# A change to a kernel

A Trainium2 kernel in raw Bass. Each change is traced through the code before it is run; then its result is given, and at the end why.

## The inputs

From the reference program:

~~~python
kernel_name = 'mk_prb_d2_jaxref_r4_e6f30c'
~~~

The reference program's inputs, by name, type and shape:

~~~text
L0_attn_x: float32 [8, 512, 256]
L0_attn_Wq: float32 [256, 1024]
L0_attn_bq: float32 [1024]
L0_attn_Wk: float32 [256, 1024]
L0_attn_bk: float32 [1024]
L0_attn_Wv: float32 [256, 1024]
L0_attn_bv: float32 [1024]
L0_attn_Wo: float32 [1024, 256]
L0_attn_bo: float32 [256]
L0_ffn_weight_int8: int8 [256, 256]
L0_ffn_weight_scale: float32 [256, 1]
L0_ffn_bias: float32 [256]
L1_attn_compare_left: float32 [256, 64]
L1_attn_compare_right: float32 [256, 64]
L1_attn_threshold: float32 [1]
L1_attn_gate_bias: float32 [1]
L1_ffn_W_r: float32 [256, 256]
L1_ffn_W_k: float32 [256, 256]
L1_ffn_W_v: float32 [256, 256]
L1_ffn_mu_r: float32 [256]
L1_ffn_mu_k: float32 [256]
~~~

## The kernel

This version passes the check below. Parts that the changes do not touch are left out, as marked.

~~~python
import concourse.bass as bass
from concourse import mybir
from contextlib import ExitStack
NB = 8
SQ = 512
D = 256
H = 16
L = 64
P = 128
NT = SQ // P
KT = D // P
NP = H // 2
# ... lines 13 to 15 left out
AHEAD = 5
# ... lines 17 to 21 left out
TOFF = [sum(P * (NT - a) for a in range(j)) for j in range(NT + 1)]
# ... lines 23 to 25 left out
HL = L // 2
C_QK = 0
C_V = C_QK + KT * NP * D
C_O = C_V + KT * H * L
C_LR = C_O + NP * D
C_WR = C_LR + KT * 4 * L
# ... lines 32 to 35 left out
def build(nc, x_d, weights_d, w8_d, bqk_d, vec_d, thr_d, gate_d, tab_d, out_d):
    f32, f16, bf16 = mybir.dt.float32, mybir.dt.float16, mybir.dt.bfloat16
# ... lines 38 to 45 left out
    with ctx:
        def sb(name, shape, dt):
            return ctx.enter_context(nc.sbuf_tensor(name, shape, dt))
        def sem(name):
            return ctx.enter_context(nc.semaphore(name))
        x_sb = sb("x_sb", [P, NB * NT, D], f32)
        xs = [[sb(f"xs{c}{u}", [P, KT, SQ], f16) for c in "hl"] for u in range(2)]
        wh = sb("wh", [P, C_END], f16)
        wl = sb("wl", [P, C_END], f16)
# ... lines 55 to 71 left out
        thr = sb("thr", [P, 1], f32)
        gate = sb("gate", [P, 1], f32)
        amax = sb("amax", [P, NB], f32)
        wmax = sb("wmax", [P, NG], f32)
        wall = sb("wall", [P, NG], f32)
        sc = sb("sc", [P, NG], f32)
        inv = sb("inv", [P, NG], f32)
        bvs = sb("bvs", [P, NP], f32)
        xmax1 = sb("xmax1", [P, 1], f32)
        xscale = sb("xscale", [P, 1], f32)
        rscale = sb("rscale", [P, 1], f32)
        sc_vo = sb("sc_vo", [P, 1], f32)
        sc_c = sb("sc_c", [P, 1], f32)
        thr_c = sb("thr_c", [P, 1], f32)
        sc_hr = sb("sc_hr", [P, 1], f32)
        sc_hv = sb("sc_hv", [P, 1], f32)
        omu = sb("omu", [P, 4], f32)
        ARENA = 112 * 1024 // 4
        arena = sb("arena", [P, ARENA], f32)
        def carver():
            at = [0]
            def carve(cols, dt=f32):
                words = (cols * (4 if dt == f32 else 2) + 3) // 4
                a = arena[:, at[0]:at[0] + words]
                at[0] += words
                assert at[0] <= ARENA, at[0]
                return a if dt == f32 else a.bitcast(dt)
            return carve
        scr = nc.dram_tensor("scr", (2, 2, 4, P, SQ), f16).ap()
        mscr = nc.dram_tensor("mscr", (3, 5, P), f32).ap()
        xscr = nc.dram_tensor("xscr", (NB, 2, P, KT, SQ), f16).ap()
        banks = [ctx.enter_context(nc.psum_tensor(f"bank{i}", [P, 512], f32)) for i in range(8)]
        carve = carver()
        t_ec, t_es, t_oc, t_os = (carve(SQ) for _ in range(4))
        r_e, r_o = (carve(SQ) for _ in range(2))
        hi_e, hi_o, lo_e, lo_o = (carve(SQ, f16) for _ in range(4))
        qs = [carve(4 * SQ, f16).rearrange("p (h s) -> p h s", h=4) for _ in range(2)]
        kd = [carve(4 * SQ, f16).rearrange("p (h s) -> p h s", h=4) for _ in range(2)]
        kz = [carve(4 * SQ, f16).rearrange("p (h s) -> p h s", h=4) for _ in range(2)]
        vf = carve(NT * P).rearrange("p (t c) -> p t c", t=NT)
        pr_all = carve(4 * OFF[NT])
# ... lines 113 to 118 stand in the diff
        otl = otl_all.bitcast(f16).rearrange("p (n s) -> p n s", n=NO)
        xqf_all = carve(KT * SQ)
        xqf = xqf_all.rearrange("p (k s) -> p k s", k=KT)
        xq_all = carve(KT * SQ, bf16)
        xq = xq_all.rearrange("p (k s) -> p k s", k=KT)
        fft = carve(2 * D)
        wst_qk = pr_all[:, 0:C_V]
        tabraw = ptf_all[:, 0:2 * SQ].rearrange("p (a s) -> p a s", a=2)
        w8st = ptf_all[:, 2 * SQ:2 * SQ + 2 * KT * D].bitcast(i32)
        wst_v = oth_all[:, 0:C_O - C_V]
        wst_r = carve(C_LR - C_O)
        xn1 = [a[:, C_O - C_V:].rearrange("p (t d) -> p t d", t=NT) for a in (oth_all, otl_all)]
        diag = otl_all[:, 0:4 * P].rearrange("p (a c) -> p a c", a=4)
        def columns_of(a):
            return [a.bitcast(f16)[:, i * KT * SQ:(i + 1) * KT * SQ].rearrange("p (k s) -> p k s", k=KT) for i in range(2)]
        def columns(b):
            if b < 2:
                return [t[:] for t in xs[b]]
            if b == NB - 2:
                return [t.bitcast(f16).rearrange("p (k s) -> p k s", k=KT) for t in (fft, xq_all)]
            return columns_of(oth_all[:, C_O - C_V:] if b == NB - 1 else xqf_all)
        nm = sb("nm", [P, 4, NT], f32)
        sm = sb("sm", [P, 4, NT], f32)
        rc = sb("rc", [P, 4, NT], f32)
        carve = carver()
        xn3 = carve(NT * D).rearrange("p (t d) -> p t d", t=NT)
        xn3h = [carve(NT * D, f16).rearrange("p (t d) -> p t d", t=NT) for _ in range(2)]
        xn3l = [carve(NT * D, f16).rearrange("p (t d) -> p t d", t=NT) for _ in range(2)]
        xf3 = carve(KT * (SQ + 1)).rearrange("p (k s) -> p k s", k=KT)
        xt3h = carve(KT * SQ, f16).rearrange("p (k s) -> p k s", k=KT)
        xt3l = carve(KT * SQ, f16).rearrange("p (k s) -> p k s", k=KT)
        ls3 = carve(SQ, f16)
        rh3 = carve(SQ, f16)
        rl3 = carve(SQ, f16)
        mixt = carve(4 * SQ).rearrange("p (a s) -> p a s", a=4)
        mix = carve(4 * SQ).rearrange("p (a s) -> p a s", a=4)
        mixh = carve(4 * SQ, f16).rearrange("p (a s) -> p a s", a=4)
        mixl = carve(4 * SQ, f16).rearrange("p (a s) -> p a s", a=4)
        pt3h = carve(NT * SQ, f16).rearrange("p (j s) -> p j s", j=NT)
        pt3l = carve(NT * SQ, f16).rearrange("p (j s) -> p j s", j=NT)
        rg = [carve(KT * SQ).rearrange("p (k s) -> p k s", k=KT) for _ in range(2)]
        kr = carve(KT * SQ).rearrange("p (k s) -> p k s", k=KT)
        kk = carve(KT * SQ).rearrange("p (k s) -> p k s", k=KT)
        kkh = carve(KT * SQ, f16).rearrange("p (k s) -> p k s", k=KT)
        kkl = carve(KT * SQ, f16).rearrange("p (k s) -> p k s", k=KT)
# ... lines 164 to 197 left out
        spread_in = sem("spread_in")
        wt_mm = sem("wt_mm")
        gdiag_done = sem("gdiag_done")
        wall_done = sem("wall_done")
        dset = sem("dset")
        qk_hi = sem("qk_hi")
        qk_lo = sem("qk_lo")
        wv_hi = sem("wv_hi")
        wv_lo = sem("wv_lo")
        wo_hi = sem("wo_hi")
        wo_lo = sem("wo_lo")
        wr_hi = sem("wr_hi")
        wr_lo = sem("wr_lo")
        w8_done = sem("w8_done")
        xm_done = sem("xm_done")
        setup_done = sem("setup_done")
        tab_done = sem("tab_done")
        xq_step = sem("xq_step")
        xq_done = sem("xq_done")
        kz_zero = sem("kz_zero")
        e_mm = sem("e_mm")
        o_mm = sem("o_mm")
        te_done = sem("te_done")
        to_done = sem("to_done")
        r0_done = sem("r0_done")
        r1_done = sem("r1_done")
        hie_done = sem("hie_done")
        hio_done = sem("hio_done")
        loe_done = sem("loe_done")
        loo_done = sem("loo_done")
        hie_sent = sem("hie_sent")
        hio_sent = sem("hio_sent")
        loe_sent = sem("loe_sent")
        loo_sent = sem("loo_sent")
        q_in = [sem(f"q_in{u}") for u in range(2)]
        k_in = [sem(f"k_in{u}") for u in range(2)]
        v_mm = sem("v_mm")
        vf_done = sem("vf_done")
        s_done = sem("s_done")
        max_done = sem("max_done")
        exp_done = sem("exp_done")
# ... lines 239 to 244 stand in the diff
        otl_done = sem("otl_done")
        f_mm = sem("f_mm")
        f_done = sem("f_done")
        fb_done = sem("fb_done")
        fx_done = sem("fx_done")
        wo_mm = sem("wo_mm")
        x1_done = sem("x1_done")
        dve_passed = sem("dve_passed")
        pool_passed = sem("pool_passed")
        xn3_done = sem("xn3_done")
        xn3h_done = sem("xn3h_done")
        xn3l_done = sem("xn3l_done")
        tr3_mm = sem("tr3_mm")
        xf3_done = sem("xf3_done")
        xt3h_done = sem("xt3h_done")
        xt3l_done = sem("xt3l_done")
        lr_mm = sem("lr_mm")
        lrh_done = sem("lrh_done")
        lrl_done = sem("lrl_done")
        mixt_done = sem("mixt_done")
        mix_done = sem("mix_done")
        mixh_done = sem("mixh_done")
        mixl_done = sem("mixl_done")
        c_mm = sem("c_mm")
        nb3_step = sem("nb3_step")
        nb3_done = sem("nb3_done")
        exp3_done = sem("exp3_done")
        pm3_done = sem("pm3_done")
        norm3_done = sem("norm3_done")
        pt3_mm = sem("pt3_mm")
        pt3h_done = sem("pt3h_done")
        pt3l_done = sem("pt3l_done")
        av3_mm = sem("av3_mm")
        r_mm = sem("r_mm")
        k_mm = sem("k_mm")
        vv_mm = sem("vv_mm")
        er_done = sem("er_done")
        st3_step = sem("st3_step")
        kr_done = sem("kr_done")
        kk_done = sem("kk_done")
        kkh_done = sem("kkh_done")
# ... lines 286 to 293 left out
        def absent(n):
            return not 0 <= n < NR
        def shared_copies(n):
            return 0 <= n < NB
        def after(engine, s, count):
            if not isinstance(count, int) or count > 0:
                engine.wait_ge(s, count)
# ... lines 301 to 315 left out
        def staged(g):
            if g in (G_Q, G_K):
                return wst_qk.rearrange("p (a q c) -> p a q c", q=4, c=L)[:, :, PAIR[g], :]
# ... lines 319 to 323 left out
        def halves(g):
            a = g - G_Q
            for e in range(2):
                for pp in range(2):
                    src = wst_qk.rearrange("p (kq x) -> p kq x", x=8 * L)[:, :, pp * 4 * L:(pp + 1) * 4 * L]
                    src = src.rearrange("p kq (c i) -> p kq c i", i=L)[:, :, PAIR[g], e * HL:(e + 1) * HL]
                    at = (2 * a + e) * P + pp * L
                    yield src, [w[:, C_QK:C_V].rearrange("p (kq x) -> p kq x", x=8 * L)[:, :, at:at + L]
                                .rearrange("p kq (s i) -> p kq s i", s=2) for w in (wh, wl)]
        def wgroup(w, g):
            if g in (G_Q, G_K):
                return w[:, C_QK:C_V].rearrange("p (a q c) -> p a q c", q=4, c=L)[:, :, PAIR[g], :]
# ... lines 336 to 341 left out
        pj, wo, sx, sy, sz, pt0, pt1, ob = banks
        def two_rows(a):
            return a[:].unsqueeze(1).broadcast_to([P, 2, D])
        def o_bank(f):
            return wo if f < AHEAD else pj
# ... lines 347 to 359 left out
        def _(sp):
# ... lines 361 to 398 left out
            def move_queries(quad, par):
                f = 2 * quad
                after(sp, q_in[par], 64 * (quad // 2))
# ... lines 402 to 405 left out
                after(sp, s_done, 12 * (quad - 1))
                for piece, sent in enumerate((hie_sent, hio_sent, loe_sent, loo_sent)):
# ... lines 408 to 410 left out
            def move_keys(quad, par):
                f = 2 * quad + 1
                after(sp, k_in[par], 96 * (quad // 2))
# ... lines 414 to 417 left out
                after(sp, s_done, 12 * (quad - 1))
                sp.wait_ge(kz_zero, 2)
                for piece, sent in enumerate((hie_sent, hio_sent, loe_sent, loo_sent)):
# ... lines 421 to 423 left out
                    if piece < 2:
                        sp.dma_start(kd[par][at:at + HL], rows).then_inc(k_in[par], 16)
                        sp.dma_start(kd[par][L + at:L + at + HL], rows).then_inc(k_in[par], 16)
# ... lines 427 to 462 left out
        def _(pool):
# ... lines 464 to 476 left out
            for g, by, dsts in ((G_Q, L ** -0.5, (cosq, sinq)), (G_K, 1.0, (cosk, sink))):
                for a, dst in enumerate(dsts):
                    last = pool.tensor_scalar(dst[:], tabraw[:, a], sc[:, g:g + 1], by, ALU.mult, ALU.mult)
                last.then_inc(tab_done, 1)
            def rotate(f):
# ... lines 482 to 485 left out
                after(pool, loe_done, f)
                pool.tensor_tensor(r_e, t_ec, t_os, ALU.subtract).then_inc(r0_done, 1)
                after(pool, loo_done, f)
                pool.tensor_tensor(r_o, t_es, t_oc, ALU.add).then_inc(r1_done, 1)
            def low_e(f):
# ... lines 491 to 493 left out
                after(pool, loe_sent, 16 * f)
                pool.tensor_tensor(lo_e, r_e, hi_e, ALU.subtract).then_inc(loe_done, 1)
            def low_o(f):
# ... lines 497 to 499 left out
                after(pool, loo_sent, 16 * f)
                pool.tensor_tensor(lo_o, r_o, hi_o, ALU.subtract).then_inc(loo_done, 1)
            def normalise(n, h, par):
                if absent(n):
# ... lines 504 to 521 left out
            def ring(n):
                b, r = n // NP - 1, n % NP
                normalise(n, 1, n % 2)
                rotate(n + AHEAD - 1)
                low_e(n + AHEAD - 1)
                low_o(n + AHEAD - 1)
# ... lines 528 to 532 left out
            for n in range(-AHEAD, NR):
# ... lines 534 to 537 left out
            def rows_low(n, par):
# ... lines 539 to 541 left out
                pool.tensor_tensor(xn3l[par], xn3, xn3h[par], ALU.subtract).then_inc(xn3l_done, 1)
# ... lines 543 to 549 left out
            def mix_low(n, a):
# ... lines 551 to 553 left out
                pool.tensor_tensor(mixl[:, a, :], mix[:, a, :], mixh[:, a, :], ALU.subtract).then_inc(mixl_done, 1)
# ... lines 555 to 560 left out
            def key_low(n, k):
# ... lines 562 to 564 left out
                pool.tensor_tensor(kkl[:, k, :], kk[:, k, :], kkh[:, k, :], ALU.subtract).then_inc(kkl_done, 1)
# ... lines 566 to 588 left out
        def _(act):
            act.wait_ge(consts, 6)
            act.activation(nm3[:, 0, 0:1], ident[:, 0:1], ACT.Exp)
            def columns_high(b, k):
# ... lines 593 to 598 left out
                act.activation(columns(b)[0][:, k], src[:], ACT.Copy).then_inc(xth_done, 1)
            def normal_rows(b):
                act.wait_ge(roots_done, 2)
                after(act, amax_done, b - 1)
                after(act, xt1_done, KT * (b - 1))
                for c in range(NT):
                    t = b * NT + c
                    last = act.activation(xn1[b % 2][:, c, :], x_sb[:, t, :], ACT.Identity, bias=nbx[:, t:t + 1], scale=nw3[:, 0, t:t + 1])
                last.then_inc(xn1_done, 1)
            def weights_high(g, done):
                act.activation(wgroup(wh, g), staged(g), ACT.Copy, scale=inv[:, g:g + 1]).then_inc(done, 1)
            act.wait_ge(rows_mm, 1)
            act.activation(fbow[:], ob[:, 0:D], ACT.Copy)
            act.activation(wsxw[:], ob[:, D:2 * D], ACT.Copy).then_inc(fb_done, 1)
            for k in range(KT):
                columns_high(0, k)
            act.wait_ge(setup_done, 1)
            for g in (G_Q, G_K):
                for src, (high, low) in halves(g):
                    act.activation(high, src, ACT.Copy, scale=inv[:, g:g + 1]).then_inc(qk_hi, 1)
            def later_weights(n):
                if n == 1 - AHEAD:
                    act.wait_ge(c_loaded, 16 * 3)
                    act.activation(w8[:], w8st.rearrange("p (k c w) -> p k c w", k=KT, w=2)[:, :, :, 0], ACT.Copy).then_inc(w8_done, 1)
                elif n == 3 - AHEAD:
                    act.wait_ge(setup_done, 2)
                    weights_high(G_V, wv_hi)
                elif n == 5:
                    act.wait_ge(setup_done, 3)
                    weights_high(G_O, wo_hi)
                elif 12 <= n < 12 + NG - G_L:
                    act.wait_ge(setup_done, 4)
                    weights_high(G_L + n - 12, wr_hi)
            def high_e(f):
                if no_phase(f):
                    return
                act.wait_ge(r0_done, f + 1)
                after(act, hie_sent, 16 * f)
                act.activation(hi_e, r_e, ACT.Copy).then_inc(hie_done, 1)
            def high_o(f):
                if no_phase(f):
                    return
                act.wait_ge(r1_done, f + 1)
                after(act, hio_sent, 16 * f)
                act.activation(hi_o, r_o, ACT.Copy).then_inc(hio_done, 1)
            def v_whole(n):
# ... lines 645 to 651 stand in the diff
                slot = 2 * par + h
                for i in tiles:
                    act.wait_ge(max_done, 4 * (2 * n + h) + {1: 1, 0: 3, 2: 3, 3: 4}[i])
                    act.activation(pr[slot][:, OFF[i]:OFF[i + 1]], s_tile[i], ACT.Exp, bias=nm[:, slot, i:i + 1],
                                   accum_out=sm[:, slot, i:i + 1]).then_inc(exp_done, 1)
            def pt_whole(n, j, h=0):
# ... lines 658 to 663 stand in the diff
                    return
                act.wait_ge(av_done, n + 1)
                after(act, wo_mm, freed(n))
                if n == NP:
                    act.wait_ge(x_sent[1], 32 * (NB // 2 - 1))
                act.activation(oth[:, n % NO], ob[:], ACT.Identity, bias=bvs[:, n % NP:n % NP + 1]).then_inc(oth_done, 1)
            def ring(n):
                e, o = (n + 1) % 2, n % 2
                out_high(n - 1)
                exps(n + 1, 0, e, (1,))
                v_whole(n)
                pt_whole(n, 0)
                high_e(n + AHEAD - 1)
# ... lines 677 to 684 stand in the diff
                if 1 <= n < NB:
                    columns_high(n, 1)
                pt_whole(n, 2)
                if shared_copies(n):
                    pt_whole(n, 2, 1)
                exps(n + 1, 1, e, (1, 0, 2))
                pt_whole(n, 3)
                exps(n + 1, 1, e, (3,))
                later_weights(n)
                if 0 <= n < NB - 1:
                    normal_rows(n + 1)
            for n in range(-AHEAD, NR + 1):
                ring(n)
            def rows_high(n, par):
                if absent3(n):
                    return
                act.wait_ge(xn3_done, made(1, n))
                act.wait_ge(av3_mm, made(4, n - 2, 3))
                act.activation(xn3h[par], xn3, ACT.Copy).then_inc(xn3h_done, 1)
            def xt_high(n, k):
                if absent3(n):
                    return
                act.wait_ge(tr3_mm, made(2, n, k))
                act.wait_ge(lr_mm, made(2, n - 1, 1))
                act.activation(xt3h[:, k, :], banks[2 + k][:], ACT.Copy).then_inc(xt3h_done, 1)
            def xt_whole(n, k):
                if absent3(n):
                    return
                act.wait_ge(mix_done, made(4, n - 1, k + 2))
                act.activation(xf3[:, k, 1:SQ + 1], banks[2 + k][:], ACT.Copy).then_inc(xf3_done, 1)
            def side_high(n, s):
                if absent3(n):
                    return
                act.wait_ge(lr_mm, made(2, n, s))
                act.wait_ge(c_mm, made(4, n - 1, 3))
                act.activation((ls3, rh3)[s], banks[2 + s][:], ACT.Copy).then_inc(lrh_done, 1)
            def exp3(n, i, par):
                if absent3(n):
                    return
                act.wait_ge(nb3_done, made(2, n, i // 2))
                act.wait_ge(pt3_mm, made(4, n - 2, 3))
                act.activation(pr3[:, par, i, :], banks[2 + i % 2][:], ACT.Exp, bias=nb3[:, par, i:i + 1], scale=sc_c[:, 0:1],
                               accum_out=sm3[:, par, i:i + 1]).then_inc(exp3_done, 1)
            def pt3_high(n, j):
# ... lines 729 to 732 left out
                act.activation(pt3h[:, j, :], banks[j % 2][:], ACT.Copy).then_inc(pt3h_done, 1)
            def mix_high(n, a):
# ... lines 735 to 738 left out
                act.activation(mixh[:, a, :], mix[:, a, :], ACT.Copy).then_inc(mixh_done, 1)
# ... lines 740 to 756 left out
            def key_high(n, k):
# ... lines 758 to 761 left out
                act.activation(kkh[:, k, :], kk[:, k, :], ACT.Copy).then_inc(kkh_done, 1)
# ... lines 763 to 797 left out
        def _(dve):
# ... lines 799 to 835 left out
            def normal_rows(b, out, done):
                for c in range(NT):
                    last = dve.tensor_scalar(out[:, c, :], x_sb[:, b * NT + c, :],
                                             mv3[:, b * NT + c, 0:1], nw3[:, 0, b * NT + c:b * NT + c + 1],
                                             ALU.subtract, ALU.mult)
# ... lines 841 to 852 left out
            def columns_low(b, k):
                dve.wait_ge(xth_done, KT * b + k + 1)
                src = banks[2 + k] if b == 0 else wo
                dve.tensor_tensor(columns(b)[1][:, k], src[:], columns(b)[0][:, k], ALU.subtract).then_inc(xtl_done, 1)
# ... lines 857 to 859 left out
            def over_partitions(count, turn):
                dve.wait_ge(wt_mm, turn + 1)
                link(dset, dve.tensor_reduce(gmax[0:count], ob[0:count, 0:P], AX.X, ALU.max))
                dve.tensor_scalar(gdiag[0:count, 0:count], ident[0:count, 0:count], gmax[0:count, 0:1], None,
                                  ALU.mult).then_inc(gdiag_done, 1)
            def weight_scale(groups, turn):
                count = groups.stop - groups.start
                if turn < 2:
                    dve.wait_ge(wall_done, turn + 1)
                    link(dset, dve.tensor_scalar(wall[:, groups], ob[:, P:P + count], 2.0 ** -60, None, ALU.max))
# ... lines 870 to 876 left out
            def weights_low(g, hi, done):
                dve.wait_ge(*hi)
                dve.scalar_tensor_tensor(out=wgroup(wl, g), in0=staged(g), scalar=inv[:, g:g + 1], in1=wgroup(wh, g),
                                         op0=ALU.mult, op1=ALU.subtract).then_inc(done, 1)
            def pairs_low(g, e):
                for i, (src, (high, low)) in enumerate(halves(g)):
                    if i // 2 == e:
                        dve.wait_ge(qk_hi, 4 * (g - G_Q) + i + 1)
                        for head in range(2):
                            last = dve.scalar_tensor_tensor(out=low[:, :, head], in0=src[:, :, head], scalar=inv[:, g:g + 1],
                                                            in1=high[:, :, head], op0=ALU.mult, op1=ALU.subtract)
# ... lines 888 to 913 left out
            def early(n):
                if n == -AHEAD:
# ... lines 916 to 920 left out
                elif n == 1 - AHEAD:
# ... lines 922 to 924 left out
                elif n == 2 - AHEAD:
# ... lines 926 to 929 left out
                elif n == 3 - AHEAD:
# ... lines 931 to 976 left out
                link(dset, dve.tensor_reduce(xscale[:], spread[:, 0], AX.X, ALU.max))
                link(dset, dve.tensor_scalar(xscale[:], xscale[:], 1.0 / 127.0, EPS, ALU.mult, ALU.max))
                link(dset, dve.reciprocal(rscale[:], xscale[:]))
                dve.wait_ge(fb_done, 1)
                link(dset, dve.tensor_scalar(wsxw[:], wsxw[:], xscale[:, 0:1], None, ALU.mult))
            def even_terms(f):
                if no_phase(f):
                    return
                odd, quad = f % 2, f // 2 % NQ
                bias, (c, z) = bcol[:, quad, odd, 0:1], ((cosq, sinq), (cosk, sink))[odd]
                dve.wait_ge(e_mm, f + 1)
                if f < 2:
                    dve.wait_ge(tab_done, f + 1)
                after(dve, r0_done, f)
                dve.scalar_tensor_tensor(out=t_ec, in0=pj[:], scalar=bias, in1=c[:], op0=ALU.add, op1=ALU.mult)
                after(dve, r1_done, f)
                dve.scalar_tensor_tensor(out=t_es, in0=pj[:], scalar=bias, in1=z[:], op0=ALU.add, op1=ALU.mult).then_inc(te_done, 1)
            def odd_terms(f):
                if no_phase(f):
                    return
                odd, quad = f % 2, f // 2 % NQ
                bias, (c, z) = bcol[:, quad, odd, 1:2], ((cosq, sinq), (cosk, sink))[odd]
                dve.wait_ge(o_mm, f + 1)
                src = o_bank(f)[:]
                dve.scalar_tensor_tensor(out=t_os, in0=src, scalar=bias, in1=z[:], op0=ALU.add, op1=ALU.mult)
                dve.scalar_tensor_tensor(out=t_oc, in0=src, scalar=bias, in1=c[:], op0=ALU.add, op1=ALU.mult).then_inc(to_done, 1)
            def maxima(n, h, par, tiles):
                if absent(n):
                    return
                slot = 2 * par + h
                for i in tiles:
                    dve.wait_ge(s_done, 3 * (2 * n + h) + S_BANK[i])
                    dve.tensor_reduce(nm[:, slot, i:i + 1], s_tile[i], AX.X, ALU.max, negate=True).then_inc(max_done, 1)
            def inverse(n, h, par):
                if absent(n):
                    return
                slot = 2 * par + h
                dve.wait_ge(exp_done, 4 * (2 * n + h) + 4)
                dve.reciprocal(rc[:, slot, :], sm[:, slot, :]).then_inc(rc_done, 1)
            def pt_whole(n, j):
                if absent(n):
# ... lines 1018 to 1023 stand in the diff
                dve.wait_ge(oth_done, n + 1)
                dve.scalar_tensor_tensor(out=otl[:, n % NO], in0=ob[:], scalar=bvs[:, n % NP:n % NP + 1], in1=oth[:, n % NO],
                                         op0=ALU.add, op1=ALU.subtract).then_inc(otl_done, 1)
            def quantise(b, step):
                if step == 0:
                    after(dve, f_mm, 2 * b)
                    if b == 0:
                        for u in range(2):
                            dve.wait_ge(x_sent[u], 32 * (NB // 2 - 2))
                    dve.tensor_tensor(xqf, xs[b % 2][0][:], xs[b % 2][1][:], ALU.add).then_inc(xq_step, 1)
                elif step == 1:
                    dve.wait_ge(xq_step, 3 * b + 1)
                    dve.tensor_scalar(xqf, xqf, rscale[:, 0:1], 127.0, ALU.mult, ALU.min).then_inc(xq_step, 1)
                elif step == 2:
                    dve.wait_ge(xq_step, 3 * b + 2)
                    dve.tensor_scalar(xqf, xqf, -128.0, MAGIC, ALU.max, ALU.add).then_inc(xq_step, 1)
                else:
                    dve.wait_ge(xq_step, 3 * b + 3)
                    if b == 0:
                        dve.wait_ge(x_sent[0], 32 * (NB // 2 - 1))
                    dve.tensor_scalar(xq, xqf, MAGIC, None, ALU.subtract).then_inc(xq_done, 1)
            def ffn_part(b, h):
                dve.wait_ge(f_mm, 2 * b + h + 1)
                after(dve, fx_done, 2 * b + h)
                dve.tensor_tensor(fft.rearrange("p (t d) -> p t d", t=2), wo[:].rearrange("p (t d) -> p t d", t=2), two_rows(wsxw),
                                  ALU.mult).then_inc(f_done, 1)
            def residual(b, h):
                dve.wait_ge(wo_mm, 16 * b + 8 * h + 8)
                dve.wait_ge(fx_done, 2 * b + h + 1)
                tiles = x_sb[:, b * NT + 2 * h:b * NT + 2 * h + 2, :]
                dve.scalar_tensor_tensor(out=tiles, in0=wo[:].rearrange("p (t d) -> p t d", t=2), scalar=sc_vo[:, 0:1], in1=tiles,
                                         op0=ALU.mult, op1=ALU.add).then_inc(x1_done, 1)
            def row_statistics(b):
                dve.wait_ge(x1_done, 2 * b + 2)
                statistics(b * NT, b + NB)
            def ring(n):
                b, r, e = n // NP, n % NP, (n + 1) % 2
                tail = b >= 1
# ... lines 1062 to 1078 stand in the diff
                    pt_whole(n, 2)
                maxima(n + 1, 1, e, (0, 2, 3))
                pt_whole(n, 3)
                odd_terms(n + AHEAD)
                inverse(n + 1, 1, e)
                if n == NP - 2:
                    quantise(0, 0)
                if n == NP - 1:
                    input_scale()
                    for step in range(1, 4):
                        quantise(0, step)
                elif n >= NP and r >= NP - 4:
                    quantise(b, r - NP + 4)
                early(n)
                first_counts(n)
                if tail and r % 4 == 3:
                    residual(b - 1, r // 4)
                if b >= 2 and r == 1:
                    row_statistics(b - 2)
            for n in range(-AHEAD, NR):
                ring(n)
            out_low(NR - 1)
            row_statistics(NB - 2)
            roots(slice(0, (NB - 1) * NT), 2)
            for h in range(2):
                ffn_part(NB - 1, h)
                residual(NB - 1, h)
            def normalised(n):
                if absent3(n):
                    return
                dve.wait_ge(tr3_mm, made(2, n - 1, 1))
                dve.wait_ge(xn3l_done, made(1, n - 1))
                normal_rows(n, xn3, xn3_done)
            def xt_low3(n, k):
                if absent3(n):
                    return
                dve.wait_ge(xf3_done, made(2, n, k))
                dve.tensor_tensor(xt3l[:, k, :], banks[2 + k][:], xt3h[:, k, :], ALU.subtract).then_inc(xt3l_done, 1)
            def side_low(n, s):
                if absent3(n):
                    return
                dve.wait_ge(lrh_done, made(2, n, s))
                if s == 0:
                    dve.tensor_tensor(ls3[L:P], banks[2][L:P, :], ls3[L:P], ALU.subtract).then_inc(lrl_done, 1)
                else:
                    dve.tensor_tensor(rl3, banks[3][:], rh3, ALU.subtract).then_inc(lrl_done, 1)
# ... lines 1125 to 1143 left out
            def pt3_low(n, j):
# ... lines 1145 to 1147 left out
                dve.tensor_tensor(pt3l[:, j, :], banks[j % 2][:], pt3h[:, j, :], ALU.subtract).then_inc(pt3l_done, 1)
# ... lines 1149 to 1213 left out
        def _(pe):
            pe.wait_ge(consts, 6)
            def columns_of_rows(b, k):
                pe.wait_ge(xn1_done, b + 1)
                after(pe, xtl_done, KT * (b - 1) + KT + k if b else 0)
# ... lines 1219 to 1222 left out
            def maxima_across(src, groups, turn):
                pe.transpose(ob[0:groups.stop - groups.start, 0:P], src[:, groups], ident[:]).then_inc(wt_mm, 1)
            def weight_maxima(groups, turn):
                pe.wait_ge(wmax_done, groups.stop)
                maxima_across(wmax, groups, turn)
            def maxima_down(groups, turn):
                count = groups.stop - groups.start
                pe.wait_ge(gdiag_done, turn + 1)
                pe.matmul(ob[:, P:P + count], ones[0:count, :], gdiag[0:count, 0:count], start=True, stop=True).then_inc(wall_done, 1)
            pe.wait_ge(diag_done, 1)
            pe.wait_ge(ones_set, 1)
            for a in range(2 * KT):
                last = pe.matmul(ob[:, a * P:(a + 1) * P], ones[:], diag[:, a], start=True, stop=True)
            last.then_inc(rows_mm, 1)
            for k in range(KT):
                columns_of_rows(0, k)
            pe.wait_ge(fb_done, 1)
            weight_maxima(slice(G_Q, G_V), 0)
            maxima_down(slice(G_Q, G_V), 0)
            def product(out, pairs, inc):
                for a, (lhs, rhs) in enumerate(pairs):
                    last = pe.matmul(out, lhs, rhs, start=(a == 0), stop=(a == len(pairs) - 1))
                if inc is not None:
                    last.then_inc(inc, 1)
            def quad_block(f, e):
                b, quad, odd = f // (2 * NQ), f // 2 % NQ, f % 2
                hi, lo = xs[b % 2]
                if f < 2:
                    pe.wait_ge(qk_lo, 2 * f + e + 1)
                if f % (2 * NQ) == 0 and e == 0:
                    if b < 2:
                        pe.wait_ge(xtl_done, KT * (b + 1))
                    else:
                        pe.wait_ge(x_in[b % 2], 32 * (b // 2))
                pairs = []
                for k in range(KT):
                    wh_, wl_ = wqk_h[:, k, quad, odd, e], wqk_l[:, k, quad, odd, e]
                    pairs += [(wh_, hi[:, k]), (wh_, lo[:, k]), (wl_, hi[:, k])]
                product((o_bank(f) if e else pj)[:], pairs, (e_mm, o_mm)[e])
            def evens(f):
                if no_phase(f):
# ... lines 1264 to 1269 stand in the diff
                    return
                if f < AHEAD:
                    after(pe, to_done, f)
                else:
                    pe.wait_ge(te_done, f + 1)
                quad_block(f, 1)
            def v(n):
                if absent(n):
                    return
                b, p = n // NP, n % NP
# ... lines 1280 to 1285 stand in the diff
                    pe.wait_ge(wv_lo, 1)
                for c in range(NT):
                    pairs = []
                    for k in range(KT):
                        xh_, xl_ = hi[:, k, c * P:(c + 1) * P], lo[:, k, c * P:(c + 1) * P]
                        wh_, wl_ = wv_h[:, k, p, :], wv_l[:, k, p, :]
                        pairs += [(xh_, wh_), (xh_, wl_), (xl_, wh_)]
                    product(pj[:, c * P:(c + 1) * P], pairs, v_mm if c == NT - 1 else None)
            def scores(n, h, tiles):
                if absent(n):
                    return
                g = 2 * n + h
                par, hh = n // 2 % 2, n % 2 * 2 + h
                if h == 0 and tiles[0] == 1 and hh == 0:
                    pe.wait_ge(q_in[par], 64 * (n // 4 + 1))
                    pe.wait_ge(k_in[par], 96 * (n // 4 + 1))
                after(pe, exp_done, 4 * g - 4 + {1: 1, 0: 3, 3: 4}[tiles[0]])
                for i in tiles:
                    out, q = s_tile[i], qs[par][:, hh, i * P:(i + 1) * P]
                    pe.matmul(out, q, kd[par][:, hh, 0:(i + 1) * P], start=True, stop=False)
                    pe.matmul(out, q, kz[par][:, hh, 0:(i + 1) * P], start=False, stop=False)
                    last = pe.matmul(out[:, i * P:(i + 1) * P], identb[:], maskb[:], start=False, stop=True)
                last.then_inc(s_done, 1)
            def pt(n, j, h, par):
                if absent(n):
                    return
                if j == 0:
                    pe.wait_ge(norm_done, 2 * n + h + 1)
                after(pe, ptf_done[h], 4 * n + j)
                for i in range(j, NT):
                    last = pe.transpose(banks[5 + h][:, (i - j) * P:(i - j + 1) * P],
                                        pr[2 * par + h][:, OFF[i] + j * P:OFF[i] + (j + 1) * P], ident[:])
                last.then_inc(pt_done[h], 1)
            def av(n):
# ... lines 1320 to 1332 stand in the diff
                if b == 0 and h == 0 and pairs[0] == 0:
                    pe.wait_ge(wo_lo, 1)
                for p in pairs:
                    slot = (NP * b + p) % NO
                    pe.wait_ge(otl_done, NP * b + p + 1)
                    if p == 0:
                        pe.wait_ge(f_done, 2 * b + h + 1)
                    for t in range(2):
                        rows = slice((2 * h + t) * P, (2 * h + t + 1) * P)
                        for a, (o, w) in enumerate(((oth, wo_h), (oth, wo_l), (otl, wo_h))):
                            last = pe.matmul(bank[:, t * D:(t + 1) * D], o[:, slot, rows], w[:, p, :],
                                             start=(p == 0 and a == 0 and t == 0), stop=(p == NP - 1 and a == 2 and t == 1),
                                             skip_group_check=True)
                    last.then_inc(wo_mm, 1)
            def ffn(b, h, bank):
                pe.wait_ge(xq_done, b + 1)
                after(pe, x1_done, 2 * b + h)
                if b == 0 and h == 0:
                    pe.wait_ge(w8_done, 1)
                    pe.wait_ge(xtl_done, KT * NB)
                for t in range(2):
                    rows = slice((2 * h + t) * P, (2 * h + t + 1) * P)
                    product(bank[:, t * D:(t + 1) * D], [(xq[:, k, rows], w8[:, k, :]) for k in range(KT)],
                            f_mm if t == 1 else None)
            def ring(n):
                b, r, o, e = n // NP - 1, n % NP, n % 2, (n + 1) % 2
                scores(n + 1, 0, (1,))
                v(n)
                pt(n, 0, 0, o)
                scores(n + 1, 0, (0, 2))
                if b >= 0:
                    if r % 4 == 0:
                        ffn(b, r // 4, wo)
                    else:
                        attended(b, r // 4, (2 * (r % 4),), wo)
                if 1 <= n < NB:
                    columns_of_rows(n, 0)
# ... lines 1370 to 1382 stand in the diff
                    columns_of_rows(n, 1)
                pt(n, 2, 0, o)
                pt(n, 2, 1, o)
                scores(n + 1, 1, (0, 2))
                pt(n, 3, 0, o)
                scores(n + 1, 1, (3,))
                pt(n, 3, 1, o)
                odds(n + AHEAD)
                av(n)
            for n in range(-AHEAD, NR):
                ring(n)
            for h in range(2):
                ffn(NB - 1, h, wo)
                attended(NB - 1, h, range(NP), wo)
            def ffn3(w_at, hi, lo, c):
                wh_, wl_ = ffn_w(wh, w_at), ffn_w(wl, w_at)
                cols = slice(c * P, (c + 1) * P)
                return [q for k in range(KT) for q in ((wh_[:, k, cols], hi(k)), (wh_[:, k, cols], lo(k)),
                                                       (wl_[:, k, cols], hi(k)))]
            def bank_free(users):
                for s, per, n, k in users:
                    if not absent3(n):
                        pe.wait_ge(s, made(per, n, k))
                        return
            def turn(n, k, *users):
                if absent3(n):
                    return
                pe.wait_ge(xn3_done, made(1, n))
                bank_free(users)
                for c in range(NT):
                    last = pe.transpose(banks[2 + k][:, c * P:(c + 1) * P], xn3[:, c, k * P:(k + 1) * P], ident[:])
                last.then_inc(tr3_mm, 1)
            def sides(n, s, *users):
                if absent3(n):
                    return
                pe.wait_ge(xt3l_done, made(2, n, 1))
                bank_free(users)
                pairs = []
                for k in range(KT):
                    a, z = lr_h[:, k, s, :], lr_l[:, k, s, :]
                    pairs += [(a, xt3h[:, k, :]), (a, xt3l[:, k, :]), (z, xt3h[:, k, :])]
                product(banks[2 + s][:], pairs, lr_mm)
# ... lines 1425 to 1458 left out
            def av3(n, j, par):
# ... lines 1460 to 1465 left out
                for c in range(KT):
                    cols = slice(c * P, (c + 1) * P)
                    for a, (vv, pp) in enumerate(((xn3h[par], pt3h), (xn3l[par], pt3h), (xn3h[par], pt3l))):
                        last = pe.matmul(banks[4 + c][:], vv[:, j, cols], pp[:, j, :], start=(j == 0 and a == 0),
# ... lines 1470 to 1517 left out
def rotation_tables():
    import numpy as np
    half = L // 2
    freq = (np.float32(1.0) / np.float32(10000.0) ** (np.float32(2.0) * np.arange(half, dtype=np.float32) / np.float32(L)))
# ... lines 1522 to 1524 left out
def kernel(**inputs):
# ... lines 1526 to 1531 left out
    def paired(q, k):
        q, k = (np.swapaxes(w.reshape(-1, NP, 2, L // 2, 2), -1, -2).reshape(-1, NP, 2, L) for w in (q, k))
        return np.stack([k[:, :, 0], q[:, :, 0], q[:, :, 1], k[:, :, 1]], axis=2).reshape(-1, NP * 4 * L)
# ... lines 1535 to 1554 left out
~~~

## The check

Each version is built for the chip and then run in the instruction-level simulator with its race detector on. The run must end, and the outputs must be finite and agree with the reference within bounds. A version can fail by a data race, a semaphore race, a deadlock, NaN or inf, wrong values, a read of memory that it has not written, or a refusal by the build. The simulator fills memory that was never written with NaN and refuses most reads of bytes that still belong to an earlier tile.

## Change 1, to the kernel above

~~~diff
--- before.py
+++ after.py
@@ -113,6 +113,10 @@
         pr = [pr_all[:, i * OFF[NT]:(i + 1) * OFF[NT]] for i in range(4)]
         ptf_all = carve(2 * TOFF[NT])
         ptf = [ptf_all[:, i * TOFF[NT]:(i + 1) * TOFF[NT]] for i in range(2)]
+        pth0 = [t[:, 0:SQ // 2].bitcast(f16) for t in ptf]
+        ptl0 = [t[:, SQ // 2:SQ].bitcast(f16) for t in ptf]
+        vh0 = vf[:, 0].bitcast(f16)[:, 0:P]
+        vl0 = vf[:, 0].bitcast(f16)[:, P:2 * P]
         oth_all = carve(NO * SQ // 2)
         otl_all = carve(NO * SQ // 2)
         oth = oth_all.bitcast(f16).rearrange("p (n s) -> p n s", n=NO)
@@ -239,6 +243,8 @@
         rc_done = sem("rc_done")
         norm_done = sem("norm_done")
         pt_done = [sem(f"pt_done{h}") for h in range(2)]
+        pth_done = [sem(f"pth_done{h}") for h in range(2)]
+        vl_done = sem("vl_done")
         ptf_done = [sem(f"ptf_done{h}") for h in range(2)]
         av_done = sem("av_done")
         oth_done = sem("oth_done")
@@ -645,7 +651,8 @@
                 if absent(n):
                     return
                 act.wait_ge(v_mm, n + 1)
-                act.activation(vf.rearrange("p t c -> p (t c)"), pj[:], ACT.Copy).then_inc(vf_done, 1)
+                act.activation(vh0, pj[:, 0:P], ACT.Copy)
+                act.activation(vf[:, 1:].rearrange("p t c -> p (t c)"), pj[:, P:], ACT.Copy).then_inc(vf_done, 1)
             def exps(n, h, par, tiles):
                 if absent(n):
                     return
@@ -658,6 +665,9 @@
                 if absent(n):
                     return
                 act.wait_ge(pt_done[h], 4 * n + j + 1)
+                if j == 0:
+                    act.activation(pth0[h], (pt0, pt1)[h][:], ACT.Copy).then_inc(pth_done[h], 1)
+                    return
                 act.activation(ptf[h][:, TOFF[j]:TOFF[j + 1]], (pt0, pt1)[h][:, 0:P * (NT - j)], ACT.Copy).then_inc(ptf_done[h], 1)
             def out_high(n):
                 if absent(n):
@@ -677,8 +687,7 @@
                 exps(n + 1, 0, e, (0, 2))
                 if 1 <= n < NB:
                     columns_high(n, 0)
-                if shared_copies(n):
-                    pt_whole(n, 0, 1)
+                pt_whole(n, 0, 1)
                 high_o(n + AHEAD - 1)
                 pt_whole(n, 1)
                 exps(n + 1, 0, e, (3,))
@@ -1018,6 +1027,16 @@
                     return
                 dve.wait_ge(pt_done[1], 4 * n + j + 1)
                 dve.tensor_copy(ptf[1][:, TOFF[j]:TOFF[j + 1]], pt1[:, 0:P * (NT - j)]).then_inc(ptf_done[1], 1)
+            def pt_low(n, h):
+                if absent(n):
+                    return
+                dve.wait_ge(pth_done[h], n + 1)
+                dve.tensor_tensor(ptl0[h], (pt0, pt1)[h][:], pth0[h], ALU.subtract).then_inc(ptf_done[h], 1)
+            def v_low(n):
+                if absent(n):
+                    return
+                dve.wait_ge(vf_done, n + 1)
+                dve.tensor_tensor(vl0, pj[:, 0:P], vh0, ALU.subtract).then_inc(vl_done, 1)
             def out_low(n):
                 if absent(n):
                     return
@@ -1062,17 +1081,18 @@
                 maxima(n + 1, 0, e, (1,))
                 out_low(n - 1)
                 maxima(n + 1, 0, e, (0, 2))
-                if not shared_copies(n):
-                    pt_whole(n, 0)
+                v_low(n)
+                pt_low(n, 0)
                 if tail and r % 4 == 0:
                     ffn_part(b - 1, r // 4)
                 maxima(n + 1, 0, e, (3,))
                 if 1 <= n < NB:
                     columns_low(n, 0)
-                pt_whole(n, 1)
+                pt_low(n, 1)
                 even_terms(n + AHEAD)
                 inverse(n + 1, 0, e)
                 maxima(n + 1, 1, e, (1,))
+                pt_whole(n, 1)
                 if 1 <= n < NB:
                     columns_low(n, 1)
                 if not shared_copies(n):
@@ -1264,6 +1284,7 @@
                     return
                 after(pe, te_done if f < AHEAD else to_done, f)
                 after(pe, vf_done, f - AHEAD + 1)
+                after(pe, vl_done, f - AHEAD + 1)
                 quad_block(f, 0)
             def odds(f):
                 if no_phase(f):
@@ -1280,6 +1301,7 @@
                 hi, lo = xs[b % 2]
                 if no_phase(n + AHEAD - 1):
                     after(pe, vf_done, n)
+                    after(pe, vl_done, n)
                 else:
                     pe.wait_ge(to_done, n + AHEAD)
                 if n == 0:
@@ -1320,13 +1342,18 @@
                 if absent(n):
                     return
                 pe.wait_ge(vf_done, n + 1)
+                pe.wait_ge(vl_done, n + 1)
                 after(pe, otl_done, n)
                 for j in range(NT):
                     for h in range(2):
                         pe.wait_ge(ptf_done[h], 4 * n + j + 1)
-                    for h in range(2):
+                    for a, (vv, pp) in enumerate(((vh0, pth0), (vl0, pth0), (vh0, ptl0)) if j == 0 else ()):
+                        for h in range(2):
+                            pe.matmul(ob[h * L:(h + 1) * L, :], vv[:, h * L:(h + 1) * L], pp[h], start=(a == 0), stop=False,
+                                      skip_group_check=True)
+                    for h in range(2 if j > 0 else 0):
                         last = pe.matmul(ob[h * L:(h + 1) * L, j * P:SQ], vf[:, j, h * L:(h + 1) * L],
-                                         ptf[h][:, TOFF[j]:TOFF[j + 1]], start=(j == 0), stop=(j == NT - 1),
+                                         ptf[h][:, TOFF[j]:TOFF[j + 1]], start=False, stop=(j == NT - 1),
                                          skip_group_check=True)
                 last.then_inc(av_done, 1)
             def attended(b, h, pairs, bank):
@@ -1370,13 +1397,13 @@
                 pt(n, 0, 1, o)
                 scores(n + 1, 0, (3,))
                 pt(n, 1, 0, o)
-                pt(n, 1, 1, o)
                 evens(n + AHEAD)
                 if n == 1 - AHEAD:
                     weight_maxima(slice(G_V, G_O), 1)
                 if n == 2 - AHEAD:
                     maxima_down(slice(G_V, G_O), 1)
                 scores(n + 1, 1, (1,))
+                pt(n, 1, 1, o)
                 if b >= 0:
                     attended(b, r // 4, (0, 1) if r % 4 == 0 else (2 * (r % 4) + 1,), wo)
                 if 1 <= n < NB:
~~~

### Trace

1. The hunks in order.
- Views `pth0`, `ptl0` over `ptf[h]` words 0:256 and 256:512, and `vh0`, `vl0` over `vf[:, 0]`.
- Semaphores `pth_done[2]`, `vl_done`.
- ACT `v_whole`: one copy becomes two, to `vh0` (f16) and `vf[:, 1:]`.
- ACT `pt_whole`, j=0: writes `pth0[h]`, increments `pth_done[h]`.
- ACT ring: `pt_whole(n, 0, 1)` on every trip.
- DVE: new `pt_low` and `v_low`.
- DVE ring: both placed, `pt_whole(n, 0)` gone, `pt_whole(n, 1)` later.
- PE `evens` and `v`: wait on `vl_done`.
- PE `av`: j=0 becomes three f16 products per head.
- PE ring: `pt(n, 1, 1)` moves behind `evens` and `scores(n+1, 1, (1,))`.

2. Shapes of the views. `TOFF` is 0, 512, 896, 1152, 1280. The j=0 block is words 0:512 of `ptf[h]`; 256 words hold 512 f16 values, so `pth0` fills 0:256, `ptl0` fills 256:512, and block j=1 begins at 512. `vf[:, 0]` is 128 words, or 256 f16: `vh0` takes 0:128 and `vl0` 128:256. The f32 copy takes `vf[:, 1:]` (384 columns) from `pj[:, P:]` (384). No allocation grows.

3. Older users of those bytes. `tabraw` is `ptf_all` words 0:1024 and `w8st` is 1024:2048, which overlaps `ptf[1]` starting at 1280. Could `ptl0[0]`, written by DVE, overtake Pool's table read? DVE waits on `pth_done[0]`; ACT waited on `pt_done[0]`; PE waited on `norm_done`, which comes from Pool's later stream. `w8st` is read by ACT at n=-4, and ACT's own `pth_done[1]` comes later. Ordered for both.

4. Does `vf_done` cover `vh0`? Only the second activation increments. The Trainium skill states that ACT's queue is strict FIFO, and `normal_rows` signals a group of ACT writes through its last one in the same form. DVE's `v_low` and PE's `av` read `vh0` after `vf_done >= n+1`. Both activations only read `pj`, so neither consumes the other's output.

5. Bank `pj`. DVE now reads it after ACT. Who may write it next? `evens(n+5)` waits `vl_done >= f-AHEAD+1 = n+1`. For n=0: f=5, count 1. `odds(5)` also uses `pj`, but waits `te_done >= 6`, which lies behind those evens. `v(n)` waits `to_done >= n+5` while phases exist; those odds came after `evens(n+4)`, which waited `vl_done >= n`. At the end, where `no_phase` holds, `after(pe, vl_done, n)` does it directly. ACT and DVE do not collide in the bank, because `v_low` waits for the increment on the second ACT copy. Every next writer is covered.

6. Banks `pt0`, `pt1`. PE's `pt(n, 1, h)` needs `ptf_done[h] >= 4n+1`. That count is now made by `pt_low`, after its read, and `pt_low` starts after `pth_done[h] >= n+1`, when ACT has finished reading. `pt(n, 0, h)` waits 4n, the full count of the previous trip. For n=8, h=1: 32, then 33 by `pt_low`, 34 by `pt_whole(8, 1)`, then 35 and 36. Each trip still makes four increments.

7. Mixed incrementers. `ptf_done[0]` is raised by DVE at j=0 and ACT at j=1..3. Can two be in flight? ACT's j=1 needs `pt_done[0] >= 4n+2`, from a PE transpose that waited for DVE's 4n+1. DVE's next needs `pth_done[0] >= n+2`, behind PE's wait on 4n+4. The same chain orders `ptf_done[1]`, where ACT makes j=2 in trips 0..7. No wait can be met by a different increment.

8. Reuse of SBUF. `pth0` for n+1 is written after `pt_done` from `pt(n+1, 0, h)`, which PE issues behind `av(n)`; the Trainium skill says matmuls complete in program order. `ptl0` follows `pth_done`. `vh0` for n+1 follows `v(n+1)`, also behind `av(n)`, and `vl0` follows `vf_done`. Overwriting is safe.

9. First reads in `av`. `vl_done >= n+1` covers `vl0`; `ptf_done[h] >= 4n+1` covers `ptl0`, and through its `pth_done` wait `pth0` also. All four are written before j=0.

10. Accumulation. With a=0, h=0 starts partitions 0:64 of `ob` and h=1 starts 64:128: separate quadrant pairs, so neither clears the other's bits. Both write all 512 columns. Later products have start=False and add, up to `stop` at j=3. Operands are [128,64] and [128,512] f16, output at most one bank. `after(pe, otl_done, n)` still guards the bank.

11. Values. The sum is vh·ph + vl·ph + vh·pl, dropping only vl·pl, about 2^-22 relative. Probabilities are normalised before the transpose, so at most about 1; f16 underflow costs order 1e-8 each. Could v exceed f16? The output `oth`, a weighted mean of the same scaled v plus bias, is already f16, and x and weights are f16 pairs. The lines that set `inv` are left out, but nothing printed suggests a large scale. The low parts use PSUM f32 minus SBUF f16 to f16, the legal form of `columns_low`.

12. Cycle hunt, middle trip n=8.
- PE issues `scores(9,0,(1,))`, `v(8)`, `pt(8,0,0)`, `scores(9,0,(0,2))`, `ffn`, `pt(8,0,1)`, `scores(9,0,(3,))`, `pt(8,1,0)`. The last needs `pt_low(8,0)`.
- DVE before it needs maxima of tiles 1, 0, 2 and `v_low(8)`, whose ACT copy follows `out_high(7)` and one exp. All of these rest on earlier PE work.
- `ffn_part` needs `f_mm`, issued before `pt(8,0,1)`.
- `pt_low(8,1)` needs ACT's `pt_whole(8,0,1)`, behind `high_e` and the (0,2) exps. Pool calls `normalise(8,1)` before `rotate`, so PE's norm wait does not depend on ACT's `high_o`.
- `evens` needs only `vl_done >= 9` and an earlier `to_done`.
- `inverse(9,0)` needs ACT's tile-3 exp, behind `pt_whole(8,1)`, whose transpose is issued.
- `maxima(9,1,(1,))` precedes DVE's `pt_whole(8,1)`, and PE now issues that score before `pt(8,1,1)`. The two moves match.

13. Trip n=1, with columns: `columns_high(1,0)` precedes ACT's `pt_whole(1,0,1)` and needs `columns_of_rows(1,0)`, issued before `pt(1,0,1)`. DVE's `columns_low(1,0)` precedes `pt_low(1,1)`, and `pt(1,1,1)` precedes `columns_of_rows(1,1)`, which needs just `columns_low(1,0)`. `columns_low(1,1)` sits behind `pt_whole(1,1)`, whose transpose comes earlier on PE. Ends: at n<0 and in ACT's extra `ring(NR)` the helpers return by `absent`. No cycle forms.

14. Weighing: no fault found. The riskiest new access is DVE's second read of `pj` in `v_low`; it is closed by `after(pe, vl_done, f - AHEAD + 1)` in `evens`, with the matching line in `v`. Residual risk lies in the hidden scale and semaphore total. The forecast is a pass.

Verdict before the run: it passes the check (chance of passing: 88 in 100).

### Result

The version passed the check.

## Why change 1 passed

A near version failed with a data race:

~~~text
PsumBankConflict: PSUM bank conflict (core 0): DVE READ(bank0) and the earlier Activation READ(bank0) both use PSUM bank 0, partitions 0-31, and nothing orders them: the earlier instruction is Activation instruction #34 and engine DVE is only synchronized with Activation instructions through #33.
Prior Instruction I-3454 : ACT Activation out=[dt.float32@arena_set+10368:[[28672, 128], [1, 384]]] in=[dt.float32@bank0_set+128:[[512, 128], [1, 384]], 0, 1, 0] func=ActivationFunctionType.Copy  update:S[vf_done]++1
[cut]
~~~

From that version to this one:

~~~diff
--- before.py
+++ after.py
@@ -245,5 +245,4 @@
         pt_done = [sem(f"pt_done{h}") for h in range(2)]
         pth_done = [sem(f"pth_done{h}") for h in range(2)]
-        vh_done = sem("vh_done")
         vl_done = sem("vl_done")
         ptf_done = [sem(f"ptf_done{h}") for h in range(2)]
@@ -653,5 +652,5 @@
                     return
                 act.wait_ge(v_mm, n + 1)
-                act.activation(vh0, pj[:, 0:P], ACT.Copy).then_inc(vh_done, 1)
+                act.activation(vh0, pj[:, 0:P], ACT.Copy)
                 act.activation(vf[:, 1:].rearrange("p t c -> p (t c)"), pj[:, P:], ACT.Copy).then_inc(vf_done, 1)
             def exps(n, h, par, tiles):
@@ -1037,5 +1036,5 @@
                 if absent(n):
                     return
-                dve.wait_ge(vh_done, n + 1)
+                dve.wait_ge(vf_done, n + 1)
                 dve.tensor_tensor(vl0, pj[:, 0:P], vh0, ALU.subtract).then_inc(vl_done, 1)
             def out_low(n):
~~~

The change gives the V product in bank 0 (`pj`) a second reader. After PE fills it, ACT runs two copies, one to `vh0` from `pj[:, 0:P]` and one to `vf[:, 1:]` from `pj[:, P:]`, and DVE's `v_low` then reads `pj[:, 0:P]`. The columns of the second copy are disjoint from DVE's, but both accesses use the same bank and partitions.

The line that keeps them apart is `dve.wait_ge(vf_done, n + 1)`, because `vf_done` is raised by the second copy. The near version put `vh_done` on the first copy and waited for that. Its message shows the result. The prior instruction is the 384-column copy reading `bank0_set+128` and updating `vf_done`, Activation #34, while DVE was synchronised only through #33. Waiting for the second copy also covers `vh0`, since ACT's queue is strict FIFO.

The deciding rule is in the Trainium skill's PSUM page and in the message: two engines must not use one bank × quadrant at once, reads against reads included, even at disjoint columns.

The other side of the read is closed by `after(pe, vl_done, f - AHEAD + 1)` in `evens` and `after(pe, vl_done, n)` in `v`, which hold back the next writer of `pj`. A version without those waits was not run.

The trace in hindsight. Step 5 decided it: `v_low` "waits for the increment on the second ACT copy", exactly the ordering whose absence failed in the near version. Step 4 supplies the other half, that `vf_done` covers `vh0`.

Step 13 is false where it says `columns_of_rows(1,1)` "needs just `columns_low(1,0)`". It also waits `xn1_done >= 2`, already met for k=0, besides `xtl_done >= 3`; some of its lines are left out. The conclusion stands. Step 12 makes the same kind of slip where it says `evens` "needs only `vl_done >= 9` and an earlier `to_done`": the code also waits `vf_done >= 9`, which `vl_done >= 9` already implies. In step 13, "the helpers return by `absent`" is too wide, since `out_high(NR - 1)` still runs in ACT's `ring(NR)`.

Step 3 and the normalised probabilities in step 11 rest on Pool lines left out; the scale of v in step 11 is an estimate. The pass settles the doubts on values, deadlock and the build for the simulator, not for a chip.

To carry over. When a PSUM evacuation is split into several copies on one engine and another engine then reads the same bank and quadrant, check that its wait covers the last copy that touches that bank and quadrant, not merely the one that produced its operand.
